# A change to a kernel

A Trainium2 kernel in raw Bass. Each change is traced through the code before it is run; then its result is given, and at the end why.

## The inputs

The reference program's inputs, by name, type and shape:

~~~text
x: float32 [64, 128, 128]
ctx_512: float32 [64, 77, 64]
L0_attn_W_in: float32 [512, 128]
L0_attn_b_in: float32 [512]
L0_attn_W_x: float32 [40, 256]
L0_attn_b_x: float32 [40]
L0_attn_W_dt: float32 [256, 8]
L0_attn_b_dt: float32 [256]
L0_attn_A_log: float32 [256, 16]
L0_attn_D: float32 [256]
L0_attn_W_out: float32 [128, 256]
L0_attn_b_out: float32 [128]
L0_xattn_ln1_g: float32 [128]
L0_xattn_ln1_b: float32 [128]
L0_xattn_ln2_g: float32 [128]
L0_xattn_ln2_b: float32 [128]
L0_xattn_a1_wq: float32 [16, 128, 32]
L0_xattn_a1_wk: float32 [16, 128, 32]
L0_xattn_a1_wv: float32 [16, 128, 32]
L0_xattn_a1_li1_w: float32 [512, 128]
L0_xattn_a1_li1_b: float32 [128]
L0_xattn_a1_lnx_g: float32 [128]
L0_xattn_a1_lnx_b: float32 [128]
L0_xattn_a1_lny_g: float32 [128]
L0_xattn_a1_lny_b: float32 [128]
L0_xattn_a1_ln3_g: float32 [128]
L0_xattn_a1_ln3_b: float32 [128]
L0_xattn_a1_li2_w: float32 [128, 512]
L0_xattn_a1_li2_b: float32 [512]
L0_xattn_a1_li3_w: float32 [512, 128]
L0_xattn_a1_li3_b: float32 [128]
L0_xattn_a2_wq: float32 [16, 128, 32]
L0_xattn_a2_wk: float32 [16, 64, 32]
L0_xattn_a2_wv: float32 [16, 64, 32]
L0_xattn_a2_li1_w: float32 [512, 128]
L0_xattn_a2_li1_b: float32 [128]
L0_xattn_a2_lnx_g: float32 [128]
L0_xattn_a2_lnx_b: float32 [128]
L0_xattn_a2_lny_g: float32 [64]
L0_xattn_a2_lny_b: float32 [64]
L0_xattn_a2_ln3_g: float32 [128]
L0_xattn_a2_ln3_b: float32 [128]
L0_xattn_a2_li2_w: float32 [128, 512]
L0_xattn_a2_li2_b: float32 [512]
L0_xattn_a2_li3_w: float32 [512, 128]
L0_xattn_a2_li3_b: float32 [128]
L0_ffn_W_r: float32 [128, 128]
L0_ffn_W_k: float32 [128, 128]
L0_ffn_W_v: float32 [128, 128]
L0_ffn_mu_r: float32 [128]
L0_ffn_mu_k: float32 [128]
L1_attn_q1_w: float32 [128, 128]
L1_attn_k1_w: float32 [128, 128]
L1_attn_k2_w: float32 [128, 128]
L1_attn_gw_w: float32 [1, 8]
L1_attn_sw_w: float32 [1, 8]
L1_attn_c_proj_w: float32 [128, 128]
L1_xattn_Wq: float32 [128, 128]
L1_xattn_bq: float32 [128]
L1_xattn_Wk: float32 [64, 128]
L1_xattn_bk: float32 [128]
L1_xattn_Wv: float32 [64, 128]
L1_xattn_bv: float32 [128]
L1_xattn_Wo: float32 [128, 128]
L1_xattn_bo: float32 [128]
L1_ffn_centroids: float32 [8, 128]
L1_ffn_gamma: float32 [8, 128]
L1_ffn_beta: float32 [8, 128]
L1_ffn_W1: float32 [8, 512, 128]
L1_ffn_b1: float32 [8, 512]
L1_ffn_W2: float32 [8, 128, 512]
L1_ffn_b2: float32 [8, 128]
~~~

## The kernel

This version passes the check below. Parts that the changes do not touch are left out, as marked.

~~~python
from contextlib import ExitStack
import numpy as np
import concourse.bass as bass
from concourse import mybir
F32 = mybir.dt.float32
BF16 = mybir.dt.bfloat16
I32 = mybir.dt.int32
U32 = mybir.dt.uint32
ALU = mybir.AluOpType
ACT = mybir.ActivationFunctionType
AX = mybir.AxisListType
T = 128
C = 128
P = 128
GROUP = 4
GT = GROUP * T
# ... lines 17 to 30 left out
    for _ in range(times):
        pe.matmul(bank[:, :].rearrange("p (a t) -> p a t", a=4), ident, bcast(ident, 1, 4))
class Phase:
# ... lines 34 to 38 left out
    def sb(self, name, shape, dt=F32):
        return self.stack.enter_context(self.nc.sbuf_tensor(f"{self.name}_{name}", shape, dt))
    def bank(self, name):
        return self.stack.enter_context(self.nc.psum_tensor(f"{self.name}_{name}", [P, 512], F32))
    def sem(self, name):
        s = self.nc.alloc_semaphore(name=f"{self.name}_{name}")
        self.sems.append(s)
        return s
# ... lines 47 to 51 left out
        self.nc.clear_and_free_semaphores(self.sems)
        self.nc.all_engine_barrier()
class Weights:
    def __init__(self):
        self.at, self.n, self.parts = {}, 0, []
    def add(self, name, a):
        a = np.asarray(a)
        assert a.ndim == 2 and a.shape[0] <= P
        self.at[name] = (self.n, a.shape)
        self.parts.append(a)
        self.n += a.shape[1]
    def packed(self):
        out = np.zeros((P, self.n), np.float32)
        for (at, shape), a in zip(self.at.values(), self.parts):
            out[: shape[0], at : at + shape[1]] = a
        return out
    def view(self, tile, name):
        at, (rows, cols) = self.at[name]
        return tile[0:rows, at : at + cols]
def row_stats(dve, src, stats, mv, done, base, mark):
    for b in range(GROUP):
        dve.bn_stats(stats[:, b, :], src(b)).then_inc(done, 1)
    dve.wait_ge(done, base + GROUP)
    dve.sem_inc(mark, 1)
    for b in range(GROUP):
        dve.bn_aggr(mv[:, b, :], stats[:, b, :]).then_inc(done, 1)
def inv_std(pool, power, mv, rstd, done, base):
    pool.tensor_scalar(rstd, mv[:, :, 1], EPS, None, ALU.add).then_inc(done, 1)
    pool.wait_ge(done, base + 1)
    pool.tensor_tensor(rstd, rstd, power, ALU.pow).then_inc(done, 1)
def normalise(dve, dst, src, mv, rstd):
    for b in range(GROUP):
        op = dve.tensor_scalar(dst(b), src(b), mv[:, b, 0:1], rstd[:, b:b + 1], ALU.subtract, ALU.mult)
    return op
def ssm_phase(nc, env, name, wd, w):
    X, XB, XC, NG = env["X"], env["XB"], env["XC"], env["NG"]
    N = 16
    U = 8
    UNIT = 4 * GT
    QUADS = 4 * NG
    PJ, N_ACT, DT, YS = 10, 9, 5, 1
    PAIRS = U // 2
    VEC = 2 * GROUP
    SETUP = 6
    cdram = env["c_rows"]
    with Phase(nc, name) as ph:
        wt, loaded = env["weights"][name]
        V = lambda k: w.view(wt, k)
        ident, w_in, b_in, w_x, b_x, w_dt, a_log, d_skip, w_out, bor, block32 = (V(k) for k in (
            "ident", "w_in", "b_in", "w_x", "b_x", "w_dt", "a_log", "d_skip", "w_out", "bor", "block32"))
        RX = w_x.shape[1] // 2
        STEP = slice(32, 41)
        INPUT = slice(64, 80)
        xT = ph.sb("xT", [P, 2, GT])
        xi = ph.sb("xi", [P, 2, 2, GT])
        zs = ph.sb("zs", [P, 2, 2, GT])
        dbc = ph.sb("dbc", [80, GT])
        Bt = ph.sb("Bt", [P, GROUP * N])
        spl = ph.sb("spl", [P, 2, GT])
        delta = ph.sb("delta", [P, 2, 2, GT])
        dx = ph.sb("dx", [P, 2, GT])
        dxT = ph.sb("dxT", [P, 2, 2, GROUP, P])
        nega = ph.sb("nega", [P, 2 * N])
        skip = ph.sb("skip", [P, 2, P])
        dA = ph.sb("dA", [P, 2, UNIT])
        yg = ph.sb("yg", [P, 2, GT])
        xr = ph.sb("xr", [P, GROUP, C])
        r = ph.sb("r", [P, GROUP, C])
        stats = ph.sb("stats", [P, GROUP, 6])
        mv = ph.sb("mv", [P, GROUP, 2])
        rstd = ph.sb("rstd", [P, GROUP])
        shift = ph.sb("shift", [P, GROUP])
        power = ph.sb("power", [P, GROUP])
        db = ph.stack.enter_context(nc.psum_tensor(f"{name}_db", [P, UNIT], F32))
        hC2 = ph.sb("hC2", [P, 32, T])
        y_pair = ph.stack.enter_context(nc.psum_tensor(f"{name}_y", [P, 2, GT], F32))
        yp = [y_pair[:, i, :] for i in range(2)]
        pair = ph.stack.enter_context(nc.psum_tensor(f"{name}_pj", [P, 2, GT], F32))
        pj = [pair[:, i, :] for i in range(2)]
        (x_in, setup, power_set, proj_mm, proj_read, c_out, dt_ready, dx_ready, diag_ready,
         dA_ready, dB_mm, h_ready, hC_dve, hC_pool, y_mm, y_step, out_mm, xr_ready, r_ready, vec, pool_step,
         x_out) = (ph.sem(k) for k in (
             "x_in", "setup", "power_set", "proj_mm", "proj_read", "c_out", "dt_ready", "dx_ready",
             "diag_ready", "dA_ready", "dB_mm", "h_ready", "hC_dve", "hC_pool", "y_mm", "y_step",
             "out_mm", "xr_ready", "r_ready", "vec", "pool_step", "x_out"))
        xT_in = [ph.sem(f"xT_in{i}") for i in range(2)]
        c_in = [ph.sem(f"c_in{i}") for i in range(2)]
        mark = ph.sem("mark")
        block = ph.block()
        def c_there(eng, g, nq):
            eng.wait_ge(c_in[nq % 2], g * 32 + 16 * (nq // 2) + 16)
        def chunked(ap):
            return ap.rearrange("p (b c t) -> p b c t", b=GROUP, c=4)
        def by_chunk(ap):
            return ap.rearrange("p (c b t) -> p b c t", c=4, b=GROUP)
        def diag(slot, c):
            return XB[:, 16 * slot + 4 * c:16 * slot + 4 * c + 4, :]
        def c_wide(q, k):
            return XB[:, 32 + 16 * (q % 2) + 4 * k:32 + 16 * (q % 2) + 4 * k + 4, :]
        def states(p):
            return XC[:, 16 * (p % 2):16 * (p % 2) + 16, :]
        def weighted(p):
            tile, at = (XC, 32 + 16 * (p % 2)) if p % 4 < 2 else (hC2, 16 * (p % 2))
            return tile[:, at:at + 16, :]
        def quarters():
            for r in range(2):
                for c in range(2):
                    yield r, c, slice(64 * r, 64 * r + 64), slice(64 * c, 64 * c + 64)
        def of_batch(tile, b):
            return tile[:, b * GT:(b + 1) * GT].rearrange("p (k t) -> p k t", k=4)
        def of_state(ap, k):
            return ap.rearrange("p (b k) t -> p b k t", k=4)[:, :, k, :]
        def lagged(g, p, lag):
            u = g * U + (p - lag)
            if isinstance(u, int) and not 0 <= u < NG * U:
                return None
            return u, (p - lag) % U, g if p >= lag else g - 1
        def there(g):
            return not (isinstance(g, int) and not 0 <= g < NG)
        def run(eng, head, step, ahead=None):
            for p in range(U):
                head(0, 0, p)
            if ahead:
                ahead()
            step(0, 0)
            with eng.Fori(1, NG - 2, 2) as g:
                step(g, 1)
                step(g + 1, 0)
            step(NG - 1, 1)
            step(NG, 0)
        def more(g):
            return not (isinstance(g, int) and g >= NG - 1)
# ... lines 184 to 194 stand in the diff
            def c_put(g, slot):
                sp.wait_ge(proj_read, g * N_ACT + 3)
                sp.dma_start(cdram[slot], dbc[0:N, :]).then_inc(c_out, 16)
                sp.wait_ge(c_out, g * 16 + 16)
            def c_get(g, slot, nq):
                if needed(2 * (4 * g + nq) - 2):
                    sp.wait_ge(hC_pool, 2 * (4 * g + nq) - 2)
                    sp.wait_ge(hC_dve, 2 * (4 * g + nq) - 2)
                sp.dma_start(XB[:, 32 + 16 * (nq % 2):48 + 16 * (nq % 2), :],
                             bcast(cdram[slot].rearrange("n (b t) -> (n b) t", b=GROUP)[16 * nq:16 * nq + 16, :], 0, P))\
                    .then_inc(c_in[nq % 2], 16)
            def step(g, slot):
                for nq in (1, 2, 3):
                    c_get(g, slot, nq)
                if more(g):
                    c_put(g + 1, 1 - slot)
                    c_get(g + 1, 1 - slot, 0)
            c_put(0, 0)
            c_get(0, 0, 0)
            step(0, 0)
            with sp.Fori(1, NG - 2, 2) as g:
                fetch(g + 1, 0)
                step(g, 1)
                fetch(g + 2, 1)
                step(g + 1, 0)
# ... lines 220 to 225 stand in the diff
                at = g * N_ACT
                if p == 0:
                    pe.wait_ge(xT_in[slot], 8 * (g - slot) + 16)
                    for j in range(2):
                        if needed(at - 1 + j):
                            pe.wait_ge(proj_read, at - 1 + j)
                        pe.matmul(pj[j][:, :], w_in[:, j * P:(j + 1) * P], xT[:, slot, :]).then_inc(proj_mm, 1)
                if p == 1:
                    pe.wait_ge(proj_read, at + 2)
                    pe.matmul(pj[0][0:RX, :], w_x[:, 0:RX], xi[:, slot, 0, :], start=True, stop=False)
                    pe.matmul(pj[0][0:RX, :], w_x[:, RX:2 * RX], xi[:, slot, 1, :], start=False, stop=True)\
                        .then_inc(proj_mm, 1)
                if p == 2:
                    pe.wait_ge(proj_read, at + 4)
                    pe.sem_inc(mark, 1)
                    for c in range(4):
                        mm = pe.transpose(pj[1][:, c * N:(c + 1) * N], dbc[INPUT, c * P:(c + 1) * P], ident[INPUT, INPUT])
                    mm.then_inc(proj_mm, 1)
                    for j in range(2):
                        if j == 1:
                            pe.wait_ge(proj_read, at + 5)
                        pe.matmul(pj[j][:, :], w_dt[STEP, j * P:(j + 1) * P], dbc[STEP, :]).then_inc(proj_mm, 1)
                if p == 5:
                    pe.wait_ge(dt_ready, (g + 1) * DT)
                    for j in range(2):
                        if j == 1 and needed(g - 1):
                            pe.wait_ge(r_ready, g - 1)
                        pe.matmul(pj[1 - j][:, :], w_in[:, (2 + j) * P:(3 + j) * P], xT[:, slot, :]).then_inc(proj_mm, 1)
                if p == 6:
                    pe.wait_ge(dx_ready, g + 1)
                    pe.wait_ge(proj_read, at + 7)
                    for j in range(2):
                        for c in range(4):
                            mm = pe.transpose(pj[j][:, c * P:(c + 1) * P], dx[:, j, c * P:(c + 1) * P], ident)
                        mm.then_inc(proj_mm, 1)
            def step(g, slot):
                for p in range(U):
                    if there(g):
                        u, nq, half = g * U + p, p // 2, p % 2
# ... lines 265 to 269 left out
                        for c in range(4):
                            for b in range(GROUP):
                                rows = slice(32 * b, 32 * b + 32)
# ... lines 273 to 276 left out
                        u, at, gy = now
                        nq = at // 2
                        if p % 2 == 1:
                            if nq == 0 and needed(gy * YS):
                                pe.wait_ge(y_step, gy * YS)
                            pe.wait_ge(hC_pool, u + 1)
                        else:
                            pe.wait_ge(hC_dve, u + 1)
                        pe.sem_inc(mark, 1)
                        for k in ((0, 1) if p % 2 == 1 else (2, 3)):
                            for r, c, rows, cols in quarters():
                                mm = pe.matmul(yp[r][cols, :].rearrange("p (b t) -> p b t", b=GROUP), ident[rows, rows],
                                               of_state(weighted(at - 1 + c)[rows], k), start=(nq == 0 and k == 0),
                                               stop=(nq == 3 and k == 3))
                        if p % 2 == 0:
                            mm.then_inc(y_mm, 1)
                    if p == 3 and there(g):
                        for r, c, rows, cols in quarters():
                            pe.matmul(chunked(yp[r][cols, :]), skip[rows, c, rows], by_chunk(xi[rows, slot, c, :]),
                                      start=False, stop=False)
                    if p == 4 and there(g - 1):
                        pe.wait_ge(y_step, g * YS)
                        if more(g) and there(g):
                            pe.wait_ge(dt_ready, (g + 2) * DT)
                        for b in range(GROUP):
                            for half in range(2):
                                mm = pe.matmul(pj[0][:, b * C:(b + 1) * C], yg[:, half, b * T:(b + 1) * T],
                                               w_out[:, half * C:(half + 1) * C], start=(half == 0), stop=(half == 1))
                        mm.then_inc(out_mm, 1)
                    if there(g) and more(g):
                        head(g + 1, 1 - slot, p)
                        if p >= 6:
                            if p == 6:
                                pe.wait_ge(proj_read, (g + 2) * N_ACT)
                            for j in range(2):
                                pe.matmul(pj[j][:, :], ident, dxT[:, 1 - slot, j, :, :].rearrange("p c d -> p (c d)"))
            run(pe, head, step)
            keep_warm(pe, pj[1], ident, 6)
        @block.scalar
        def _(act):
            act.preload_act_table_set("natural_log_exp_and_others")
            act.wait_ge(loaded, 16)
            act.activation(nega[:, :], a_log, ACT.Exp).then_inc(setup, 1)
            act.wait_ge(setup, SETUP)
            def head(g, slot, p):
                at = g * PJ
                if p == 0:
                    for j in range(2):
                        act.wait_ge(proj_mm, at + j + 1)
                        if needed((g - 2) * PAIRS + 2):
                            act.wait_ge(y_mm, (g - 2) * PAIRS + 2)
                        act.activation(by_chunk(xi[:, slot, j, :]), chunked(pj[j][:, :]), ACT.Identity, bias=b_in[:, j:j + 1])\
                            .then_inc(proj_read, 1)
                if p == 1:
                    act.wait_ge(proj_mm, at + 3)
                    if needed(g):
                        act.wait_ge(c_out, g * 16)
                    act.activation(chunked(dbc[0:41, :]), by_chunk(pj[0][0:41, :]), ACT.Identity, bias=b_x[0:41, :])\
                        .then_inc(proj_read, 1)
                    act.activation(dbc[INPUT, :], pj[0][INPUT, :], ACT.Identity, bias=b_x[INPUT, :]).then_inc(proj_read, 1)
                if p == 2:
                    act.wait_ge(proj_mm, at + 4)
                    if needed(g * GROUP):
                        act.wait_ge(diag_ready, g * GROUP)
                    act.activation(Bt[:, :], pj[1][:, 0:GROUP * N], ACT.Identity).then_inc(proj_read, 1)
                    for j in range(2):
                        act.wait_ge(proj_mm, at + 5 + j)
                        if needed(g * DT):
                            act.wait_ge(dt_ready, g * DT)
                        act.activation(spl[:, j, :], pj[j][:, :], ACT.Abs).then_inc(dt_ready, 1)
                if p == 3:
                    act.wait_ge(dt_ready, g * DT + 2)
                    act.activation(spl[:, :, :], spl[:, :, :], ACT.Exp, scale=-1.0).then_inc(dt_ready, 1)
                    act.wait_ge(dt_ready, g * DT + 3)
                    act.activation(spl[:, :, :], spl[:, :, :], ACT.Ln, bias=1.0).then_inc(dt_ready, 1)
                if p == 5:
                    for j in range(2):
                        act.wait_ge(proj_mm, at + 7 + j)
                        if needed((g - 1) * YS):
                            act.wait_ge(y_step, (g - 1) * YS)
                        act.activation(zs[:, slot, j, :], pj[1 - j][:, :], ACT.Silu, bias=b_in[:, 2 + j:3 + j]).then_inc(proj_read, 1)
                    act.preload_act_table_set("natural_log_exp_and_others")
                if p == 6:
                    for j in range(2):
                        act.wait_ge(proj_mm, at + 9 + j)
                        if needed((g - 1) * U):
                            act.wait_ge(dB_mm, (g - 1) * U)
                        act.activation(dxT[:, slot, j, :, :].rearrange("p c d -> p (c d)"), pj[j][:, :], ACT.Identity)\
                            .then_inc(proj_read, 1)
            def decay(g, slot, p):
                u, nq, half = g * U + p, p // 2, p % 2
                if p == 0:
                    act.wait_ge(dt_ready, (g + 1) * DT)
                if needed(u - 1):
                    act.wait_ge(h_ready, u - 1)
                for k in range(4):
                    n = half * N + 4 * nq + k
                    o = act.activation(dA[:, p % 2, :].rearrange("p (b k t) -> p b k t", b=GROUP, k=4)[:, :, k, 1:T],
                                       by_batch(delta[:, slot, half, :])[:, :, 1:T], ACT.Exp, scale=nega[:, n:n + 1])
                o.then_inc(dA_ready, 1)
            def step(g, slot):
                for p in range(U):
                    if there(g):
                        if p < U - 1:
                            decay(g, slot, p + 1)
                        elif more(g):
                            decay(g + 1, 1 - slot, 0)
                    if p == 7 and there(g - 1):
                        act.wait_ge(pool_step, g * 4)
                        for b in range(GROUP):
                            o = act.activation(X[:, (g - 1) * GROUP + b, :], r[:, b, :], ACT.Identity, scale=rstd[:, b:b + 1],
                                               bias=shift[:, b:b + 1])
                        o.then_inc(x_out, 1)
                    if there(g) and more(g):
                        head(g + 1, 1 - slot, p)
            run(act, head, step, lambda: decay(0, 0, 0))
        @block.vector
        def _(dve):
            dve.memset(dA[:, :, :], 0.0).then_inc(setup, 1)
            dve.wait_ge(loaded, 16)
            for j in range(2):
                dve.tensor_scalar(skip[:, j, :], ident, d_skip[:, j:j + 1], None, ALU.mult).then_inc(setup, 1)
            dve.memset(Bt[:, :], 0.0).then_inc(setup, 1)
            dve.wait_ge(setup, 5)
            dve.tensor_scalar(nega[:, :], nega[:, :], -1.0, None, ALU.mult).then_inc(setup, 1)
            dve.wait_ge(setup, SETUP)
            def head(g, slot, p):
                if p == 3:
                    dve.wait_ge(dt_ready, g * DT + 4)
                    if needed((g - 1) * U - 1):
                        dve.wait_ge(dA_ready, (g - 1) * U)
                    dve.scalar_tensor_tensor(delta[:, slot].rearrange("p a t -> p (a t)"),
                                             pair[:, :, :].rearrange("p a t -> p (a t)"), 0.0,
                                             spl[:, :, :].rearrange("p a t -> p (a t)"), ALU.max, ALU.add)\
                        .then_inc(dt_ready, 1)
            def step(g, slot):
                for p in range(U):
                    if there(g):
                        u, nq, half = g * U + p, p // 2, p % 2
                        dve.wait_ge(dB_mm, u + 1)
                        dve.wait_ge(dA_ready, u + 1)
                        if needed(u - 1):
                            dve.wait_ge(hC_pool, u - 1)
                        dve.tensor_tensor_scan(states(p).rearrange("p m t -> p (m t)"), dA[:, p % 2, :], db[:, :], 0.0,
                                               ALU.mult, ALU.add).then_inc(h_ready, 1)
                        dve.wait_ge(h_ready, u + 1)
                        c_there(dve, g, nq)
                        if needed(g * PAIRS + nq - 1):
                            dve.wait_ge(y_mm, g * PAIRS + nq - 1)
                        dve.tensor_tensor(of_state(weighted(p), 3), of_state(states(p), 3), c_wide(nq, 3), ALU.mult)\
                            .then_inc(hC_dve, 1)
                    if p == 2 and there(g - 1):
                        dve.wait_ge(y_mm, g * PAIRS)
                        if needed(g - 1):
                            dve.wait_ge(out_mm, g - 1)
                        dve.tensor_tensor(yg[:, :, :].rearrange("p r t -> p (r t)"),
                                          y_pair[:, :, :].rearrange("p r t -> p (r t)"),
                                          zs[:, 1 - slot].rearrange("p r t -> p (r t)"), ALU.mult).then_inc(y_step, 1)
                    if p == 4 and there(g - 1):
                        dve.wait_ge(out_mm, g)
                        dve.wait_ge(xr_ready, g)
                        if needed(g - 1):
                            dve.wait_ge(x_out, g - 1)
                        dve.tensor_tensor(r[:, :, :], by_batch(pj[0][:, :]), xr[:, :, :], ALU.add).then_inc(r_ready, 1)
                    if p == 5 and there(g - 1):
                        dve.wait_ge(r_ready, g)
                        row_stats(dve, lambda b: r[:, b, :], stats[:, :, :], mv[:, :, :], vec, (g - 1) * VEC, mark)
                    if there(g) and more(g):
                        head(g + 1, 1 - slot, p)
            run(dve, head, step)
        @block.gpsimd
# ... lines 448 to 454 stand in the diff
                if p in (2, 3, 5, 6):
                    if p == 2:
                        pool.wait_ge(proj_read, g * N_ACT + 5)
                        if needed((g - 1) * U):
                            pool.wait_ge(dB_mm, (g - 1) * U)
                    for c in {2: (0,), 3: (1,), 5: (2,), 6: (3,)}[p]:
                        pool.tensor_tensor(diag(slot, c).rearrange("p q (k t) -> p (q k) t", k=4),
                                           bcast(Bt[:, c * N:(c + 1) * N], 2, 32), bcast(block32, 1, N), ALU.mult)\
                            .then_inc(diag_ready, 1)
                if p == 4:
                    pool.wait_ge(dt_ready, (g + 1) * DT)
                    if needed(g * PJ):
                        pool.wait_ge(proj_mm, g * PJ)
                    for j in range(2):
                        o = pool.tensor_tensor(by_chunk(dx[:, j, :]), chunked(delta[:, slot, j, :]),
                                               by_chunk(xi[:, slot, j, :]), ALU.mult)
                    o.then_inc(dx_ready, 1)
            def step(g, slot):
                for p in range(U):
                    if there(g):
                        u, nq = g * U + p, p // 2
                        pool.wait_ge(h_ready, u + 1)
                        c_there(pool, g, nq)
                        if needed(g * PAIRS + nq - 1):
                            pool.wait_ge(y_mm, g * PAIRS + nq - 1)
                        pool.tensor_tensor(
                            weighted(p).rearrange("p (b k) t -> p b k t", k=4)[:, :, 0:3, :],
                            states(p).rearrange("p (b k) t -> p b k t", k=4)[:, :, 0:3, :],
# ... lines 483 to 488 stand in the diff
                        head(g + 1, 1 - slot, p)
                    if p == 5 and there(g - 1):
                        pool.wait_ge(vec, g * VEC)
                        if needed(g - 1):
                            pool.wait_ge(x_out, g - 1)
                        pool.sem_inc(mark, 1)
                        inv_std(pool, power[:, :], mv[:, :, :], rstd[:, :], pool_step, (g - 1) * 4)
                        pool.wait_ge(pool_step, (g - 1) * 4 + 2)
                        pool.tensor_tensor(shift[:, :], mv[:, :, 0], rstd[:, :], ALU.mult).then_inc(pool_step, 1)
                        pool.wait_ge(pool_step, (g - 1) * 4 + 3)
                        pool.sem_inc(mark, 1)
                        pool.tensor_scalar(shift[:, :], shift[:, :], -1.0, None, ALU.mult).then_inc(pool_step, 1)
            run(pool, head, step)
def wide_attention_phase(nc, env, name, wd, w, kind):
    X, XB, XC, NG = env["X"], env["XB"], env["XC"], env["NG"]
    own = kind == "self"
    D = 32
    HD = 16 * D
    TK = T if own else env["S"]
    CK = C if own else env["CTX"]
    NT = HD // P
    N = NG * GROUP
    SCALE = float(D) ** -0.5
    with Phase(nc, name) as ph:
        wt, loaded = env["weights"][name]
        V = lambda k: w.view(wt, k)
        ident, wq, wk, wv, wo, bor, gx, bx, gy, by, sel = (V(k) for k in (
            "ident", "wq", "wk", "wv", "wo", "bor", "gx", "bx", "gy", "by", "sel"))
        bias_q, bias_k, bias_v = ph.sb("bias_q", [P, NT]), ph.sb("bias_k", [P, NT]), ph.sb("bias_v", [P, HD])
        pick = ph.sb("pick", [P, 4, P], BF16)
        ident16 = ph.sb("ident16", [P, P], BF16)
        ones = ph.sb("ones", [P, 32])
        xin = ph.sb("xin", [P, GROUP, C])
        xT = ph.sb("xT", [P, GT])
        qT = ph.sb("qT", [P, 2, NT, GT])
        kT = ph.sb("kT", [P, 2, NT, GROUP * TK])
        v = ph.sb("v", [P, 2, GROUP, HD])
        stats = ph.sb("stats", [P, 2, GROUP, 6])
        mv = ph.sb("mv", [P, 2, GROUP, 2])
# ... lines 528 to 546 left out
        pj = [pair[:, i, :] for i in range(2)]
        (bias_mm, folded, power_set, s1_mm, max_ready, split_ready, turn_mm, nmT_ready, s2_mm, exp_ready,
         mask_ready, sum_mm, ln_ready, rinv_ready, pv_mm, oT_ready, out_mm, out_read, vec, pool_step, x1_normed,
         x1_ready, xin_ready, x1b_ready, proj_mm, by_act, by_dve, xc_ready) = (ph.sem(k) for k in (
# ... lines 551 to 554 left out
        ctx_in = [ph.sem(f"ctx_in{i}") for i in range(2)]
        mark = ph.sem("mark")
        padded = ph.sem("padded")
# ... lines 558 to 598 left out
        def half(h):
            return slice(CK * h, CK * h + CK)
        def k_cols(j):
            return slice(2 * TK * (j % 3), 2 * TK * (j % 3) + 2 * TK)
# ... lines 603 to 619 left out
        def _(pe):
# ... lines 621 to 626 left out
            def job_own(g, n):
# ... lines 628 to 635 left out
                elif what == "q":
                    if i == 0:
                        pe.wait_ge(*emptied(0, g))
                    mm = pe.matmul(bank[:, :], wq[:, i * P:(i + 1) * P], xT[:, :])
                elif what == "k":
                    mm = pe.matmul(bank[:, :], wk[:, i * P:(i + 1) * P], xT[:, :])
                else:
                    mm = pe.matmul(bank[:, 0:HD], xT[:, i * T:(i + 1) * T], wv)
                mm.then_inc(proj_mm, 1)
            def job_context(g, n):
# ... lines 646 to 659 left out
                elif what == "q":
                    pe.wait_ge(*emptied(n - 2, g))
                    mm = pe.matmul(pj[i % 2][:, :], wq[:, i * P:(i + 1) * P], xT[:, :])
# ... lines 663 to 673 left out
            def first_scores(n):
# ... lines 675 to 683 left out
                for j in range(NT):
                    for r in range(4):
                        rows = slice(32 * r, 32 * r + 32)
# ... lines 687 to 696 left out
            def second_scores(n):
                s, b = n // GROUP % 2, n % GROUP
                pe.wait_ge(nmT_ready, n + 1)
                for j in range(NT):
                    for r in range(4):
# ... lines 702 to 705 left out
                        rows = slice(32 * r, 32 * r + 32)
                        pe.matmul(sc[r][0:TK, j * T:(j + 1) * T], pick[rows, j, 0:TK], nmT[rows, n % 2, :],
                                  start=True, stop=False)
                    for r in range(4):
                        rows = slice(32 * r, 32 * r + 32)
# ... lines 711 to 769 left out
        def _(act):
            act.preload_act_table_set("natural_log_exp_and_others")
            act.wait_ge(loaded, 16)
            def empty(g, n):
# ... lines 774 to 777 left out
                if what == "x":
                    op = act.activation(xT[:, :], pj[g * NJ % 2 if own else 0][:, :], ACT.Identity)
# ... lines 780 to 817 left out
            def x1_norm(g):
                act.wait_ge(pool_step, g * POOL + 4)
                moved(lambda b: XC[:, g * GROUP + b, :], lambda b: X[:, g * GROUP + b, :], 0).then_inc(x1_normed, 1)
# ... lines 821 to 851 left out
        def _(dve):
# ... lines 853 to 873 left out
            def x1_stats(g):
# ... lines 875 to 877 left out
                row_stats(dve, lambda b: X[:, g * GROUP + b, :], stats[:, 0], mv[:, 0], vec, g * VEC, mark)
# ... lines 879 to 922 left out
            def maxima(n):
# ... lines 924 to 926 left out
                for r in range(4):
                    dve.tensor_reduce(nmax[:, r, :], sc[r][:, 0:4 * TK].rearrange("p (h t) -> p h t", h=4),
                                      AX.X, ALU.max, negate=True).then_inc(max_ready, 1)
# ... lines 930 to 984 left out
        def _(pool):
# ... lines 986 to 1001 left out
            def x1_spread(g):
                gb = slice(g * GROUP, (g + 1) * GROUP)
# ... lines 1004 to 1026 left out
            def residual(g):
                gb = slice(g * GROUP, (g + 1) * GROUP)
# ... lines 1029 to 1068 left out
def narrow_attention_phase(nc, env, name, wd, w):
    X, NG = env["X"], env["NG"]
# ... lines 1071 to 1077 left out
    with Phase(nc, name) as ph:
# ... lines 1079 to 1087 left out
        xT = ph.sb("xT", [P, GT])
# ... lines 1089 to 1111 left out
        pj = [pair[:, i, :] for i in range(2)]
        (bias_mm, setup, power_set, s1_mm, max_ready, split_ready, turn_mm, nmT_ready, s2_mm, exp_ready,
         sum_mm, ln_ready, rinv_ready, pv_mm, oT_ready, out_mm, out_read, vec, pool_step, x1b_ready,
         proj_mm, by_act, v_ready, x_out) = (ph.sem(k) for k in (
             "bias_mm", "setup", "power_set", "s1_mm", "max_ready", "split_ready", "turn_mm",
             "nmT_ready", "s2_mm", "exp_ready", "sum_mm", "ln_ready", "rinv_ready", "pv_mm", "oT_ready", "out_mm",
             "out_read", "vec", "pool_step", "x1b_ready", "proj_mm", "by_act", "v_ready", "x_out"))
        ctx_in = [ph.sem(f"ctx_in{i}") for i in range(2)]
        w2_in = ph.sem("w2_in")
        v_zeroed = ph.sem("v_zeroed")
# ... lines 1122 to 1148 left out
        (numbered, row_mm, xe_ready, score_mm, pick_step, count_mm, place, listed, sorting) = (ph.sem(k) for k in (
            "numbered", "row_mm", "xe_ready", "score_mm", "pick_step", "count_mm", "place", "listed", "sorting"))
        own_keys = ph.sem("own_keys")
        scattered = [ph.sem(f"scattered{i}") for i in range(RING)]
        PICK, PLACE, SORT = 7, 4, 4
        mark = ph.sem("mark")
# ... lines 1155 to 1160 left out
        def half(h):
            return slice(CK * h, CK * h + CK)
# ... lines 1163 to 1167 left out
        def ring(g):
            return slice(g % RING * GROUP, (g % RING + 1) * GROUP)
# ... lines 1170 to 1173 left out
        def _(sp):
            ahead, ahead_loaded, ahead_in_dram = env["next"][name]
            sp.dma_start(ahead[:, :], ahead_in_dram).then_inc(ahead_loaded, 16)
            for g in range(NG):
# ... lines 1178 to 1180 left out
                if 1 <= g <= E + 1:
                    at = slice((g - 1) * FE, g * FE)
# ... lines 1183 to 1187 left out
        def _(pe):
            pe.wait_ge(loaded, 16)
            pe.wait_ge(setup, 1)
            pe.matmul(pj[1][:, 0:C], bv128[:, :], wo).then_inc(bias_mm, 1)
            keep_warm(pe, ob, ident, 1)
            pe.wait_ge(setup, SET)
            def turn_x(g):
                if g:
                    pe.wait_ge(v_ready, 2 * g)
                for b in range(GROUP):
                    mm = pe.transpose(pj[0][:, b * T:(b + 1) * T], X[:, g * GROUP + b, :], ident)
                mm.then_inc(proj_mm, 1)
            def queries(g):
# ... lines 1201 to 1203 left out
                pe.matmul(pj[1][:, :], wq, xT[:, :]).then_inc(proj_mm, 1)
# ... lines 1205 to 1216 left out
            def first_scores(n):
# ... lines 1218 to 1221 left out
                for two in range(2):
# ... lines 1223 to 1226 left out
                    for r in (2 * two, 2 * two + 1):
                        rows = slice(32 * r, 32 * r + 32)
# ... lines 1229 to 1238 left out
            def second_scores(n):
                s, b = n // GROUP % 2, n % GROUP
                pe.wait_ge(nmT_ready, n + 1)
                for j in range(4):
                    for r in range(4):
# ... lines 1244 to 1247 left out
                        rows = slice(32 * r, 32 * r + 32)
                        pe.matmul(sc[r][0:TK, j * T:(j + 1) * T], pick[rows, j, 0:TK], nmT[rows, b % 2, :],
                                  start=(j == 0), stop=False)
                for r in range(4):
                    rows = slice(32 * r, 32 * r + 32)
# ... lines 1253 to 1337 left out
        def _(act):
            act.preload_act_table_set("natural_log_exp_and_others")
            act.wait_ge(loaded, 16)
            act.wait_ge(setup, SET)
            def turned_x(g):
                act.wait_ge(proj_mm, g * NJ + 1)
                act.activation(xT[:, :], pj[0][:, :], ACT.Identity).then_inc(by_act, 1)
# ... lines 1345 to 1398 left out
        def _(dve):
            dve.wait_ge(loaded, 16)
            dve.tensor_copy(bv128[:, :], V("bv").broadcast_to([P, P])).then_inc(setup, 1)
            dve.tensor_copy(pick[:, :, :], bcast(sel, 2, P)).then_inc(setup, 1)
            dve.tensor_copy(ident16[:, :], ident).then_inc(setup, 1)
            dve.memset(nsplit[:, :, :], 0.0).then_inc(setup, 1)
            dve.memset(ones[:, :, :], 0.0).then_inc(setup, 1)
            dve.tensor_scalar(scale_q[:, :], own_head, SCALE, None, ALU.mult).then_inc(setup, 1)
            dve.wait_ge(setup, 6)
            for j in range(4):
                last = dve.memset(ones[:, j, D * j:D * j + D], 1.0)
            last.then_inc(setup, 1)
            dve.tensor_scalar(bias_q[:, :], scale_q[:, :], V("bq"), None, ALU.mult).then_inc(setup, 1)
            dve.tensor_scalar(bias_all[:, :], V("bq"), SCALE, None, ALU.mult).then_inc(setup, 1)
            dve.wait_ge(bias_mm, 1)
            dve.tensor_tensor(bias_o[:, :], pj[1][:, 0:C], V("bor")[:, 0:C], ALU.add).then_inc(setup, 1)
            dve.wait_ge(setup, SET)
# ... lines 1416 to 1433 left out
            def maxima(n):
                if n:
                    dve.wait_ge(split_ready, 2 * n)
                for r in range(4):
                    dve.wait_ge(s1_mm, 2 * n + r // 2 + 1)
                    dve.tensor_reduce(nmax[:, r, :], sc[r][:, 0:4 * TK].rearrange("p (h t) -> p h t", h=4),
                                      AX.X, ALU.max, negate=True).then_inc(max_ready, 1)
# ... lines 1441 to 1473 left out
            def choose(g):
# ... lines 1475 to 1481 left out
                dve.tensor_reduce(best, found, AX.X, ALU.max).then_inc(pick_step, 1)
# ... lines 1483 to 1487 left out
                dve.tensor_reduce(kbest[:, s, :], key[:, s], AX.X, ALU.max).then_inc(pick_step, 1)
# ... lines 1489 to 1491 left out
                dve.tensor_reduce(here[:, s, :], mine[:, s].rearrange("p b e -> p e b"), AX.X, ALU.add).then_inc(pick_step, 1)
                dve.wait_ge(pick_step, at + 6)
                dve.tensor_tensor(so_far[:, (g + 1) % 3, :], so_far[:, g % 3, :], here[:, s, :], ALU.add).then_inc(pick_step, 1)
            def locate(g):
# ... lines 1496 to 1500 left out
                dve.tensor_reduce(posf[:, s, :], key[:, s], AX.X, ALU.add).then_inc(place, 1)
# ... lines 1502 to 1507 left out
            def make_table():
# ... lines 1509 to 1511 left out
                dve.tensor_reduce(ntile[:, :], filled[:, :, :], AX.X, ALU.add).then_inc(listed, 1)
# ... lines 1513 to 1517 left out
                dve.tensor_reduce(owner[:, :], past[:, :, :], AX.X, ALU.add).then_inc(listed, 1)
# ... lines 1519 to 1521 left out
                dve.tensor_reduce(begin[:, :], past[:, :, :], AX.X, ALU.max).then_inc(listed, 1)
# ... lines 1523 to 1552 left out
        def _(pool):
# ... lines 1554 to 1557 left out
            pool.wait_ge(setup, SET)
            def residual(g):
# ... lines 1560 to 1562 left out
                pool.tensor_tensor(x1b[:, g % 2], X[:, g * GROUP:(g + 1) * GROUP, :], bcast(bias_o[:, :], 1, GROUP), ALU.add)\
# ... lines 1564 to 1599 left out
def mlp_phase(nc, env, name, wd, w, last):
    X, XB, XC, NG = env["X"], env["XB"], env["XC"], env["NG"]
    YS = 3
    with Phase(nc, name) as ph:
# ... lines 1604 to 1622 left out
        (bias_mm, folded, power_set, vec_x, vec_y, pool_x, pool_y, z_ready, z_turned, zT_ready, h_mm, h_ready,
         y_mm, resid_ready, y_ready, y_normed, y_scaled, out_ready) = (ph.sem(k) for k in (
# ... lines 1625 to 1629 left out
        mark = ph.sem("mark")
# ... lines 1631 to 1633 left out
        def rows_of(g):
            return slice(g * GROUP, (g + 1) * GROUP)
# ... lines 1636 to 1697 left out
        def _(dve):
# ... lines 1699 to 1716 left out
            def norm_y(g):
                dve.wait_ge(pool_y, 2 * (g + 1))
                normalise(dve, lambda b: X[:, g * GROUP + b, :] if last else y[:, g % YS, b, :],
# ... lines 1720 to 1734 left out
        def _(pool):
# ... lines 1736 to 1738 left out
            def residual(g):
# ... lines 1740 to 1743 left out
                if last:
                    pool.wait_ge(resid_ready, RES * g + 1)
                    pool.sem_inc(mark, 1)
                    pool.tensor_tensor(resid[:, g % 2], resid[:, g % 2], X[:, rows_of(g), :], ALU.add)\
# ... lines 1748 to 1777 left out
def channel_mix_phase(nc, env, name, wd, w):
    X, NG = env["X"], env["NG"]
    YS = 3
    with Phase(nc, name) as ph:
# ... lines 1782 to 1785 left out
        xT = ph.sb("xT", [P, 2, GROUP, T + 1])
# ... lines 1787 to 1796 left out
        (power_set, folded, zeroed, x_turned, xT_ready, r_mm, k_mm, r_ready, k_ready, k2_ready, out_mm,
         out_read, y_ready, vec, pool_step, x_out) = (ph.sem(n) for n in (
# ... lines 1799 to 1802 left out
        mark = ph.sem("mark")
# ... lines 1804 to 1811 left out
        def _(pe):
            pe.wait_ge(folded, 6)
            pe.wait_ge(zeroed, 1)
            def turn(g):
                if g >= 2:
                    pe.wait_ge(xT_ready, g - 1)
                for b in range(GROUP):
                    mm = pe.transpose(tp[g % 2][:, b * T:(b + 1) * T], X[:, g * GROUP + b, :], ident)
                mm.then_inc(x_turned, 1)
            def keys(g):
# ... lines 1822 to 1824 left out
                pe.matmul(kp[g % 2][:, :], wk, xT[:, g % 2, :, 1:T + 1], start=True, stop=False)
                pe.matmul(kp[g % 2][:, :], wk_prev, xT[:, g % 2, :, 0:T], start=False, stop=True).then_inc(k_mm, 1)
            def receptances(g):
                if g >= 2:
                    pe.wait_ge(r_ready, g - 1)
                for b in range(GROUP):
                    pe.matmul(rp[g % 2][:, b * C:(b + 1) * C], xT[:, g % 2, b, 1:T + 1], wr, start=True, stop=False)
                    mm = pe.matmul(rp[g % 2][:, b * C:(b + 1) * C], xT[:, g % 2, b, 0:T], wr_prev, start=False, stop=True)
# ... lines 1833 to 1851 left out
        def _(act):
            act.wait_ge(zeroed, 1)
            def turned(g):
# ... lines 1855 to 1857 left out
                act.activation(xT[:, g % 2, :, 1:T + 1], by_batch(tp[g % 2][:, :]), ACT.Identity).then_inc(xT_ready, 1)
# ... lines 1859 to 1876 left out
        def _(dve):
# ... lines 1878 to 1883 left out
            def gated(g):
# ... lines 1885 to 1891 left out
                dve.tensor_tensor(y[:, g % YS], y[:, g % YS], X[:, g * GROUP:(g + 1) * GROUP, :], ALU.add).then_inc(y_ready, 1)
# ... lines 1893 to 1896 left out
            def norm(g):
                dve.wait_ge(pool_step, 2 * (g + 1))
                normalise(dve, lambda b: X[:, g * GROUP + b, :], lambda b: y[:, g % YS, b, :], mv[:, g % 2], rstd[:, g % 2])\
# ... lines 1900 to 1906 left out
        def _(pool):
            pool.memset(power[:, :], -0.5).then_inc(power_set, 1)
            pool.memset(xT[:, :, :, 0:1], 0.0).then_inc(zeroed, 1)
# ... lines 1910 to 1927 left out
def linear_attention_phase(nc, env, name, wd, w):
    X, XC, NG = env["X"], env["XC"], env["NG"]
# ... lines 1930 to 1936 left out
    with Phase(nc, name) as ph:
# ... lines 1938 to 1943 left out
        xT = ph.sb("xT", [P, GT])
# ... lines 1945 to 1970 left out
        pj = [ph.bank(f"proj{i}") for i in range(2)]
        (power_set, setup, zeroed, fold_mm, folded, qn_ready, vp_ready, proj_mm, by_act, by_dve, s1_mm, s2_mm, m1_dve, m1_act,
         m1_pool, m2_dve, m2_act, m2_pool, av1_mm, o1_ready, e_mm, e_ready, av2_mm, o12_ready, out_mm, out_read, vec,
         pool_step, x_out) = (ph.sem(n) for n in (
             "power_set", "setup", "zeroed", "fold_mm", "folded", "qn_ready", "vp_ready", "proj_mm", "by_act", "by_dve", "s1_mm",
             "s2_mm", "m1_dve", "m1_act", "m1_pool", "m2_dve", "m2_act", "m2_pool", "av1_mm", "o1_ready", "e_mm",
             "e_ready", "av2_mm", "o12_ready", "out_mm", "out_read", "vec", "pool_step", "x_out"))
        mark = ph.sem("mark")
# ... lines 1979 to 2003 left out
        def _(pe):
            pe.wait_ge(loaded, 16)
            pe.matmul(pj[1][:, 0:H], wkT, sw).then_inc(fold_mm, 1)
            def head(g, slot, half):
                if half == (0, 0):
                    if g:
                        pe.wait_ge(by_dve, (g - 1) * N_DVE + 14)
                    for b in range(GROUP):
                        mm = pe.transpose(pj[0][:, b * T:(b + 1) * T], X[:, g * GROUP + b, :], ident)
                    mm.then_inc(proj_mm, 1)
                if half == (0, 1):
# ... lines 2015 to 2018 left out
                    pe.matmul(pj[1][:, :], wk, xT[:, :]).then_inc(proj_mm, 1)
                if half == (1, 0):
                    pe.wait_ge(by_act, g * N_ACT + 2)
                    for b in range(GROUP):
                        mm = pe.matmul(pj[1][:, b * 2 * H:(b + 1) * 2 * H], xT[:, b * T:(b + 1) * T], gs[:, :])
                    mm.then_inc(proj_mm, 1)
                if half == (1, 1):
                    pe.matmul(pj[0][:, :], wk2, xT[:, :]).then_inc(proj_mm, 1)
                if half == (2, 0):
                    pe.wait_ge(by_dve, g * N_DVE + 5)
                    pe.matmul(pj[1][:, 2 * BH:3 * BH], tri, ga[:, 0, :]).then_inc(proj_mm, 1)
                    pe.matmul(pj[0][:, :], wq, xT[:, :]).then_inc(proj_mm, 1)
# ... lines 2031 to 2044 left out
            def scores(keys, queries, b, done):
                for r in range(4):
                    rows = slice(32 * r, 32 * r + 32)
# ... lines 2048 to 2055 left out
            def step(g, slot, more):
                for p in range(GROUP):
# ... lines 2058 to 2068 left out
                    if now := lagged(g, p, 2, slot):
                        n, gv, b, s = now
                        pe.wait_ge(o1_ready, n + 1)
                        if n == 0:
                            pe.wait_ge(setup, 1)
# ... lines 2074 to 2116 left out
        def _(act):
            act.preload_act_table_set("natural_log_exp_and_others")
            act.wait_ge(loaded, 16)
            def head(g, slot, half):
                N = g * N_ACT
                if half == (0, 0):
                    act.wait_ge(proj_mm, g * PJ + 1)
                    act.activation(xT[:, :], pj[0][:, :], ACT.Identity).then_inc(by_act, 1)
# ... lines 2125 to 2195 left out
        def _(dve):
            dve.wait_ge(loaded, 16)
            dve.tensor_copy(gs[:, 0:H], gw).then_inc(folded, 1)
            dve.tensor_scalar(neg[:, :], ident, -1.0, None, ALU.mult).then_inc(setup, 1)
# ... lines 2200 to 2240 left out
            def normed(g):
                dve.wait_ge(pool_step, (g + 1) * 2)
                normalise(dve, lambda b: X[:, g * GROUP + b, :], lambda b: y[:, g % 2, b, :], mv[:, :, :], rstd[:, :])\
                    .then_inc(x_out, 1)
            def step(g, slot, more):
                for p in range(GROUP):
# ... lines 2247 to 2270 left out
                    if now := lagged(g, p, 3, slot):
                        n, _, b, s = now
                        dve.wait_ge(out_mm, n + 1)
                        dve.tensor_tensor(y[:, s, b, :], acc[b % 2][:, 2 * T:2 * T + C], X[:, n, :], ALU.add).then_inc(out_read, 1)
# ... lines 2275 to 2293 left out
        def _(pool):
# ... lines 2295 to 2300 left out
            def head(g, slot, half):
                if half == (2, 0):
# ... lines 2303 to 2307 left out
                    pool.tensor_copy(vp[:, slot].rearrange("p b r (j c) -> p (b r) j c", j=4)[:, :, :, 0:D],
                                     X[:, g * GROUP:(g + 1) * GROUP, :].rearrange("p b (r j d) -> p (b r) j d", r=4, j=4))\
# ... lines 2310 to 2334 left out
def experts_phase(nc, env, name, wd, w, out):
    X, XB, XC, NG, E = env["X"], env["XB"], env["XC"], env["NG"], env["E"]
    table = env["sorted"]
    NB = NG * GROUP
# ... lines 2339 to 2353 left out
    with Phase(nc, name) as ph:
# ... lines 2355 to 2373 left out
        (powered, gate_step, vec_z, pool_z, z_ready, zturned, zT_ready, hid_mm, hid_ready, y_mm, r_ready, x_ready, vec_r,
         pool_r, res_ready, idx_ready) = (ph.sem(k) for k in (
             "powered", "gate_step", "vec_z", "pool_z", "z_ready", "zturned", "zT_ready", "hid_mm", "hid_ready", "y_mm",
             "r_ready", "x_ready", "vec_r", "pool_r", "res_ready", "idx_ready"))
        we_in = [ph.sem(f"we_in{i}") for i in range(WS)]
        rt_in = [ph.sem(f"rt_in{i}") for i in range(RT)]
        stored = [ph.sem(f"stored{i}") for i in range(2)]
        mark = ph.sem("mark")
# ... lines 2382 to 2576 left out
def decoder_kernel(nc, dram, weights, NB, S, CTX, E, out, phases=PHASES):
    ctx = ExitStack()
    with ctx:
        X, XB, XC = (ctx.enter_context(nc.sbuf_tensor(n, [P, NB, C], F32)) for n in ("X", "XB", "XC"))
        env = {"X": X, "XB": XB, "XC": XC, "NG": NB // GROUP, "S": S, "CTX": CTX, "E": E}
        env["x"] = dram["x"].rearrange("b t c -> t b c")
        env["xT"] = dram["xT"]
# ... lines 2584 to 2592 left out
        at, (_, n) = weights["experts"].at["w2"]
# ... lines 2594 to 2622 left out
def lay_out_weights(i):
# ... lines 2624 to 2724 left out
    E, F, _ = a("W1").shape
    NB = f["x"].shape[0]
# ... lines 2727 to 2740 left out
def prepare(nc, i, phases=PHASES):
    x, c, E = np.asarray(i["x"]), np.asarray(i["ctx_512"]), np.asarray(i["L1_ffn_gamma"]).shape[0]
    arrays = {
        "x": x,
        "xT": np.ascontiguousarray(x.transpose(2, 0, 1)).reshape(C, -1),
# ... lines 2746 to 2769 left out
~~~

## The check

Each version is built for the chip and then run in the instruction-level simulator with its race detector on. The run must end, and the outputs must be finite and agree with the reference within bounds. A version can fail by a data race, a semaphore race, a deadlock, NaN or inf, wrong values, a read of memory that it has not written, or a refusal by the build. The simulator fills memory that was never written with NaN and refuses most reads of bytes that still belong to an earlier tile.

## Change 1, to the kernel above

~~~diff
--- before.py
+++ after.py
@@ -184,11 +184,13 @@
         @block.sync
         def _(sp):
             sp.dma_start(wt[:, :], wd).then_inc(loaded, 16)
+            sp.dma_start(xT[:, 0, :], env["xT"][:, 0:GT]).then_inc(xT_in[0], 16)
+            sp.dma_start(xT[:, 1, :], env["xT"][:, GT:2 * GT]).then_inc(xT_in[1], 16)
+            for g in range(4):
+                quarter = slice(g * NG, (g + 1) * NG)
+                sp.dma_start(X[:, quarter, :], env["x"][:, quarter, :]).then_inc(x_in, 16)
             ahead, ahead_loaded, ahead_in_dram = env["next"][name]
             sp.dma_start(ahead[:, :], ahead_in_dram).then_inc(ahead_loaded, 16)
-            sp.dma_start(xT[:, 0, :], env["xT"][:, 0:GT]).then_inc(xT_in[0], 16)
-            sp.dma_start(xT[:, 1, :], env["xT"][:, GT:2 * GT]).then_inc(xT_in[1], 16)
-            sp.dma_start(X[:, :, :], env["x"]).then_inc(x_in, 16)
             def fetch(g, slot):
                 sp.wait_ge(proj_mm, (g - 2) * PJ + 8)
                 sp.dma_start(xT[:, slot, :], env["xT"][:, bass.ds(g * GT, GT)]).then_inc(xT_in[slot], 16)
@@ -220,6 +222,9 @@
             step(NG - 1, 1)
         @block.tensor
         def _(pe):
+            pe.wait_ge(setup, 1)
+            for _ in range(5):
+                pe.matmul(pj[1][:, :], dA[:, 0, 0:P], dA[:, 0, 0:GT])
             pe.wait_ge(loaded, 16)
             pe.wait_ge(setup, SETUP)
             def head(g, slot, p):
@@ -448,7 +453,6 @@
         def _(pool):
             pool.memset(power[:, :], -0.5).then_inc(power_set, 1)
             pool.wait_ge(power_set, 1)
-            pool.wait_ge(x_in, 16)
             pool.wait_ge(loaded, 16)
             pool.wait_ge(setup, SETUP)
             def head(g, slot, p):
@@ -483,6 +487,7 @@
                             XB[:, 32 + 16 * (nq % 2):48 + 16 * (nq % 2), :].rearrange("p (k b) t -> p b k t", k=4)[:, :, 0:3, :],
                             ALU.mult).then_inc(hC_pool, 1)
                     if p == 1 and there(g - 1):
+                        pool.wait_ge(x_in, 64)
                         pool.tensor_tensor(xr[:, :, :], X[:, bass.ds((g - 1) * GROUP, GROUP), :], bcast(bor, 1, GROUP),
                                            ALU.add).then_inc(xr_ready, 1)
                     if there(g) and more(g):
~~~

### Trace

1. The diff in order.
   - Hunk 1 (sync): the two `xT` loads and the `X` load now come before the `ahead` load. `X` is cut into four DMAs, each adding 16 to `x_in`.
   - Hunk 2 (tensor): `pe.wait_ge(setup, 1)`, then five matmuls into `pj[1]` that read `dA[:, 0, ...]`.
   - Hunk 3 (gpsimd): the initial `pool.wait_ge(x_in, 16)` is removed.
   - Hunk 4 (gpsimd): `pool.wait_ge(x_in, 64)` is added before the `xr` add at p == 1.

2. Do the quarters cover `X`? `X` is `[P, NB, C]` and `NG` is `NB // GROUP`, so NB = 4·NG. The slices are 0..NG, NG..2NG, 2NG..3NG and 3NG..4NG. They are disjoint and complete, and source and destination use the same slice. Destination rows differ, so the four DMAs need no order among themselves.

3. Can `x_in` mislead its reader? Four DMAs in flight share one semaphore, and the Trainium skill's DMA page warns that an intermediate count does not say which bytes landed. The only wait shown is for 64 = 4·16, the full total, so all four have landed. Nothing increments `x_in` later, so the constant also holds inside the loop.

4. Who touches `X` in this phase? The pool add reads it directly after the wait for 64. ACT writes `X[:, (g - 1) * GROUP + b, :]` at p == 7 after `act.wait_ge(pool_step, g * 4)`. Those `pool_step` increments are issued at pool's p == 5, after the p == 1 wait of the same step. For g = 1, pool passes 64 at p = 1, brings `pool_step` to 4 at p = 5, and ACT then writes. The load is therefore ordered before the overwrite. At step g = 0, `there(-1)` is false, so neither side touches `X`. At g = NG, the old wait still stands passed.

5. Do the moved `xT` loads disturb their counts? Each slot's semaphore still gets 16 from its first load. PE waits `8 * (g - slot) + 16`: 16 for g = 0 slot 0, 16 for g = 1 slot 1, and 32 for g = 2 slot 0 after `fetch`. Nothing changes. The `ahead` load keeps its own semaphore.

6. Are the warm-up operands legal? `dA[:, 0, 0:P]` is 128×128 stationary and `dA[:, 0, 0:GT]` is 128×512 moving, both fp32 in SBUF. The output is 512 fp32 columns, exactly one bank. The shapes fit.

7. Is `pj[1]` safe? Its first shown use afterwards is the `w_in` matmul for j = 1, on the same engine and in order; ACT reads it only after `proj_mm` reaches 2. DVE and pool setup do not touch it. This raises no conflict.

8. Can a later `dA` write overtake the warm-up reads? ACT's `decay(0, 0, 0)` waits `dt_ready` 5, which depends on ACT work behind `proj_mm` from PE matmuls issued after the warm-up. MATMULs complete in program order, so the reads are finished.

9. Who writes `dA` before the warm-up reads? `dve.memset(dA[:, :, :], 0.0).then_inc(setup, 1)` is DVE's first instruction. The question is whether `setup >= 1` means that memset. Increments of `setup` are:
   - DVE memset of `dA`: 1.
   - DVE `skip`, j = 0, 1: 2.
   - DVE memset of `Bt`: 1.
   - DVE `nega` scaling after `wait_ge(setup, 5)`: 1.
   - ACT `activation(nega[:, :], a_log, ACT.Exp)`: 1.

   The total is 6 = `SETUP`. ACT's increment waits only for `loaded` 16. It has no wait on DVE's memset.

10. Follow the other order. The memset covers 2·2048 = 4096 fp32 per partition, about 4.3 µs at one element per cycle and 0.96 GHz. ACT needs the weight load and one 32-column Exp. If ACT finishes first, `setup` becomes 1, PE passes, and it reads `dA` while DVE is still writing it. If DVE finishes first, the read is of zeros. Nothing in the code decides between them. The older waits for 5 and 6 demand every earlier increment, so they never relied on which came first. The new threshold does.

11. Does any other wait close it? `pe.wait_ge(loaded, 16)` and `pe.wait_ge(setup, SETUP)` stand after the warm-up matmuls. Nothing precedes them on PE but the ambiguous wait. The discarded `pj[1]` result cannot alter outputs, since the next matmul there starts afresh, so wrong values are not the expected symptom.

12. Weighing: the `x_in` and `xT` changes hold. The fault is `pe.wait_ge(setup, 1)`, which two unordered increments, from DVE and ACT, can meet. The ambiguity exists on every schedule, while the resulting unordered access to `dA` is its consequence. The forecast is a report of a semaphore race at `setup`, with a data race on `dA` as the nearest alternative.

Verdict before the run: it fails with a semaphore race (chance of passing: 10 in 100).

### Result

The version failed with a semaphore race.

~~~text
SemaphoreRace: PE (I-218) waits for semaphore $110 ssm_setup >= 1, which can be met by DVE (I-1876) (incremented it to 1) and also by Activation (I-1383) (incremented it to 5): on hardware the wait may pass after either.
~~~

## Trying a fix

Steps 9 and 10 found this: DVE (I-1876, to 1) is the `dA` memset, Activation (I-1383, to 5) the `nega` Exp, and PE (I-218) the new `pe.wait_ge(setup, 1)`. The Exp's increment must be ordered after the memset's; an ACT wait supplies that and leaves all counts alone.

~~~diff
--- before.py
+++ after.py
@@ -322,4 +322,5 @@
             act.preload_act_table_set("natural_log_exp_and_others")
             act.wait_ge(loaded, 16)
+            act.wait_ge(setup, 1)
             act.activation(nega[:, :], a_log, ACT.Exp).then_inc(setup, 1)
             act.wait_ge(setup, SETUP)
~~~

ACT's increment now follows the increment that PE's wait counts, so it cannot meet that wait first. DVE's other increments follow its memset in queue order. The new ACT wait has the same single first producer, and the memset waits for nothing, so no cycle arises. `SETUP` stays 6 and no space is added. The remaining risk is a race that the first report hid, in the warm-up's `dA` or `pj[1]` accesses or the `X` quarters; steps 3, 4, 7 and 8 argue against it. Chance of passing: 88 in 100.

The patched version passed the check.

The patch cures the fault: PE's wait now passes only after the `dA` memset. It gives up the overlap of the `nega` Exp with that memset, though the two share no bytes. A semaphore incremented by the memset alone would keep it. The feared second race did not appear. The `X` quarters, the moved loads and the warm-up passed together, none proven alone; the patched version was not run on a chip.

## Why change 1 failed

Where each increment adds 1, as here, a wait for at least a count is safe against an increment that it did not count only if that increment is ordered after the wait or after the increments that it counted. ACT's was ordered after neither. The checker's message shows that it refuses such a wait even when the run takes the harmless order. Before the change, the thresholds 5 and `SETUP` = 6 each required every increment then possible.

On a chip PE could read `dA` during the memset (not run). The product in `pj[1]` is never read. The `w_in` matmul then writes that bank, and since the same call reuses `pj` for each group it must overwrite, though its default flag is not printed. The outputs are therefore likely unharmed.

The trace in hindsight. The forecast was right, and by the real cause. Step 9 decided it: it listed the `setup` increments, 6 in all, and saw that ACT's has no wait on the memset. Step 10's recount holds: 2 × 2048 = 4096 elements, about 4.3 µs at 0.96 GHz.

Step 11's "the next matmul there starts afresh" rests on an unprinted default flag; the group-by-group reuse of `pj` supports it.

The first run does not by itself settle steps 2 to 8; the patched version keeps the `x_in`, `xT` and warm-up operand changes and passes. The unordered `dA` access named in step 12 is gone there, since ACT's increment now follows the memset's.

To carry over. When a new wait takes a low threshold on a semaphore that several engines increment, list every increment that could arrive first. Unless the threshold demands all increments possible by then, either order each other increment after the wait or after the awaited increment, or give the awaited event a semaphore that it alone increments.
